# A change to a kernel

A Trainium2 kernel in raw Bass. Each change is traced through the code before it is run; then its result is given, and at the end why.

## The inputs

From the reference program:

~~~python
kernel_name = 'mk_perceiver_d4_seqx_r4_c9b012'
~~~

The reference program's inputs, by name, type and shape:

~~~text
x: float32 [32, 32, 256]
ctx_768: float32 [32, 257, 192]
L0_xattn_Wq: float32 [256, 256]
L0_xattn_bq: float32 [256]
L0_xattn_Wk: float32 [192, 256]
L0_xattn_bk: float32 [256]
L0_xattn_Wv: float32 [192, 256]
L0_xattn_bv: float32 [256]
L0_xattn_Wo: float32 [256, 256]
L0_xattn_bo: float32 [256]
L0_attn_Wq: float32 [256, 256]
L0_attn_Wk: float32 [256, 256]
L0_attn_Wv: float32 [256, 256]
L0_attn_Wo: float32 [256, 256]
L0_attn_Wqp: float32 [256, 256]
L0_attn_Wkp: float32 [256, 256]
L0_attn_lambda_raw: float32 [16]
L0_ffn_gate_w: float32 [256, 8]
L0_ffn_gate_b: float32 [8]
L0_ffn_w1: float32 [8, 256, 1024]
L0_ffn_b1: float32 [8, 1024]
L0_ffn_w2: float32 [8, 1024, 256]
L0_ffn_b2: float32 [8, 256]
L1_xattn_Wq: float32 [256, 256]
L1_xattn_bq: float32 [256]
L1_xattn_Wk: float32 [192, 256]
L1_xattn_bk: float32 [256]
L1_xattn_Wv: float32 [192, 256]
L1_xattn_bv: float32 [256]
L1_xattn_Wo: float32 [256, 256]
L1_xattn_bo: float32 [256]
L1_attn_w_qkv: float32 [256, 768]
L1_attn_w_out: float32 [256, 256]
L1_attn_b_out: float32 [256]
L1_attn_gamma: float32 [256]
L1_attn_beta: float32 [256]
L1_ffn_gate: float32 [256, 16]
L1_ffn_W1: float32 [16, 256, 512]
L1_ffn_b1: float32 [16, 512]
L1_ffn_W2: float32 [16, 512, 256]
L1_ffn_b2: float32 [16, 256]
L2_xattn_Wq: float32 [256, 512]
L2_xattn_Wk: float32 [192, 512]
L2_xattn_Wv: float32 [192, 512]
L2_xattn_Wo: float32 [512, 256]
L2_xattn_bo: float32 [256]
L2_attn_attention_mask: int32 [4, 512]
L2_attn_ln_attn_g: float32 [256]
L2_attn_ln_attn_b: float32 [256]
L2_attn_Wq: float32 [256, 256]
L2_attn_bq: float32 [256]
L2_attn_Wk: float32 [256, 256]
L2_attn_bk: float32 [256]
L2_attn_Wv: float32 [256, 256]
L2_attn_bv: float32 [256]
L2_attn_ln_conv_g: float32 [256]
L2_attn_ln_conv_b: float32 [256]
L2_attn_conv_w: float32 [256, 64, 4]
L2_attn_conv_b: float32 [256]
L2_attn_ln_boom_g: float32 [256]
L2_attn_ln_boom_b: float32 [256]
L2_attn_Wb: float32 [1024, 256]
L2_attn_bb: float32 [1024]
L2_attn_Wu: float32 [256, 1024]
L2_attn_bu: float32 [256]
L2_ffn_Wr: float32 [256, 8]
L2_ffn_br: float32 [8]
L2_ffn_W1: float32 [8, 256, 256]
L2_ffn_b1: float32 [8, 256]
L2_ffn_W2: float32 [8, 256, 256]
L2_ffn_b2: float32 [8, 256]
L3_xattn_Wq: float32 [256, 256]
L3_xattn_bq: float32 [256]
L3_xattn_Wk: float32 [192, 256]
L3_xattn_bk: float32 [256]
L3_xattn_Wv: float32 [192, 256]
L3_xattn_bv: float32 [256]
L3_attn_Wq: float32 [256, 16, 16]
L3_attn_Wk: float32 [256, 16, 16]
L3_attn_Wv: float32 [256, 16, 16]
L3_attn_Wout: float32 [16, 16, 256]
L3_ffn_qw: float32 [256, 256]
L3_ffn_qb: float32 [256]
L3_ffn_kw: float32 [256, 64]
L3_ffn_kb: float32 [64]
L3_ffn_vw: float32 [256, 64]
L3_ffn_vb: float32 [64]
L3_ffn_ow: float32 [256, 256]
L3_ffn_ob: float32 [256]
L3_ffn_gate_w: float32 [256, 8]
L3_ffn_w1: float32 [8, 256, 512]
L3_ffn_w2: float32 [8, 512, 256]
L3_ffn_norm1_w: float32 [256]
L3_ffn_norm2_w: float32 [256]
~~~

## The kernel

This version passes the check below. Parts that the changes do not touch are left out, as marked.

~~~python
from collections import namedtuple
from contextlib import ExitStack, contextmanager, nullcontext
import numpy as np
import concourse.bass as bass
from concourse import mybir
F32, F32R = mybir.dt.float32, mybir.dt.float32r
ALU = mybir.AluOpType
ACT = mybir.ActivationFunctionType
AX = mybir.AxisListType
ds = bass.ds
P = 128
B, S, D = 32, 32, 256
T = B * S
NT = T // P
BT = P // S
DC = D // P
LK, DK = 257, 192
LP = LK + LK % 2
BANK = 512
LN_EPS = 1e-5
RMS_EPS = 1e-6
NEG = -1.0e30
# ... lines 23 to 42 left out
    out["down8"] = np.tile(8 - np.arange(8), (P, 1)).astype(f)
    out["down16"] = np.tile(16 - np.arange(16), (P, 1)).astype(f)
    out["steps"] = np.tile((P * np.arange(NT)).astype(f), (P, 1))
    out["firsts"] = np.tile((P * np.arange(most_blocks(16, 3) + 1)).astype(f), (P, 1))
    out["spare"] = (np.arange(most_blocks(16, 3))[None, :] * P + p[:, None] + 1 - first_result()).astype(f)
    out["row"] = np.tile(np.arange(P).astype(f), (P, 1))
    out["targets"] = (1 + np.arange(3 * NT)[None, :] * P + p[:, None]).astype(f)
    out["eps"] = np.tile(np.array([LN_EPS, RMS_EPS, LN_EPS ** 2], f), (P, 1))
# ... lines 51 to 62 left out
    turned = np.zeros((B, 2 * P, LK), c.dtype)
    turned[:, 0:DK], turned[:, DK] = c.transpose(0, 2, 1), 1.0
    turned = turned.reshape(NT, BT, 2, P, LK).transpose(3, 0, 2, 1, 4)
# ... lines 66 to 129 left out
    def moe(gate, bias, b1, b2, tiled=True):
# ... lines 131 to 151 left out
def stage(k, names):
    k.stages += 1
    sems = {n: k.nc.alloc_semaphore(name=f"{n}_{k.stages}") for n in names.split()}
    clear_retired(k)
    with k.nc.Block() as block:
        yield block, namedtuple("Semaphores", sems)(**sems)
    k.retired = list(sems.values())
# ... lines 159 to 163 left out
def buffers(k, dtype=F32, **shapes):
    with ExitStack() as ctx:
        k.buffers += 1
        made = {n: ctx.enter_context(k.nc.sbuf_tensor(f"{n}_{k.buffers}", list(s), dtype)) for n, s in shapes.items()}
        yield namedtuple("Buffers", made)(**made)
def fetch_weights(k, sp):
    i = k.fetched
    if i < min(k.fetch_to, len(k.order)):
        k.fetched += 1
        name = k.order[i]
        width = held(k.fields[name])
        sp.dma_start(k.store[:, i % 2, 0:width], k.packed[name][:, 0:width]).then_inc(k.weights_loaded[i % 2], 16)
FIELDS = "wq wk wv wo bq bk bv bo wqp wkp lam gamma gamma2 beta conv cb g1 b1 g2 b2 g3 b3 gate gb"
FAR = ("ctx_turned", "ctx_rows", "ctx_tails")
# ... lines 178 to 182 left out
    views, at = {}, 0
# ... lines 184 to 194 left out
    return Weights(at=(k.weights_loaded[i % 2], 16 * (i // 2 + 1)), **views)
def place(k, name, wanted):
    at = 0
# ... lines 198 to 202 left out
def keep_awake(k, bank, n):
    for _ in range(n):
        k.nc.tensor.matmul(bank, k.ident, k.consts[:, 0:bank.shape[1]], start=True, stop=True)
def spread(ap, n, axis):
    shape = list(ap.shape)
    return ap.unsqueeze(axis).broadcast_to(shape[:axis] + [n] + shape[axis:])
# ... lines 209 to 213 left out
        def _(sp):
            for pair in range(NT // 2):
                sp.dma_start(k.x[:, 2 * pair:2 * pair + 2, :], k.in_x[:, 2 * pair:2 * pair + 2, :]).then_inc(x_loaded[pair], 16)
            sp.dma_start(k.consts[:], k.in_const).then_inc(s.consts_loaded, 16)
            fetch_weights(k, sp)
            sp.wait_ge(s.consts_loaded, 16)
        @block.scalar
        def _(act):
            act.wait_ge(s.consts_loaded, 16)
            nc.scalar.activation(k.warm[:], k.eps[:, 0:1], ACT.Sqrt)
        @block.vector
        def _(dve):
            for t in range(NT):
                dve.wait_ge(x_loaded[t // 2], 16)
                nc.vector.bn_stats(k.stats[:, t, :], k.x[:, t, :]).then_inc(s.noted, 1)
            for t in range(NT):
                dve.wait_ge(s.noted, t + 1)
                nc.vector.bn_aggr(k.mv[:, t, :], k.stats[:, t, :])
def load_early(k, sp, s, early, ahead=()):
# ... lines 233 to 251 left out
def prepare(k, src, z, ht=None, padded=None, jobs=(), token_major=(), gain=None, shift=None, w_at=None,
# ... lines 253 to 264 left out
    total = {e: owner.count(e) for e in ("act", "dve")}
    rank = [owner[:n].count(owner[n]) for n in range(len(units))]
    BANKS = 4
# ... lines 268 to 292 left out
        def _(sp):
            load_early(k, sp, s, early, ahead)
            if diagonal is not None:
                sp.wait_ge(s.diagonal_cleared, 2)
                for q in range(2):
                    sp.wait_ge(*taken(len(units) - 2 + q, 0))
                spread_values(k, sp, *diagonal, 0, s.values_kept)
# ... lines 300 to 553 left out
        def _(pe):
            for t in range(NT):
                for c in range(DC):
                    last = nc.tensor.transpose(k.ps[:, t // 2, (t % 2) * D + c * P:(t % 2) * D + (c + 1) * P],
                                               src[:, c, t * P:(t + 1) * P], k.ident)
                if t % 2:
                    last.then_inc(s.turned, 1)
        @block.scalar
        def _(act):
            nc.scalar.activation(k.warm[:], k.eps[:, 0:1], ACT.Sqrt)
        @block.vector
        def _(dve):
            def note(q):
                dve.wait_ge(s.added, q + 1)
                for t in range(2 * q, 2 * q + 2):
                    nc.vector.bn_stats(k.stats[:, t, :], dst[:, t, :]).then_inc(s.noted, 1)
            for q in range(NT // 2):
                dve.wait_ge(s.turned, q + 1)
                nc.vector.tensor_tensor(dst[:, 2 * q:2 * q + 2, :], adds[:, 2 * q:2 * q + 2, :],
                                        k.ps[:, q, :].rearrange("p (t d) -> p t d", d=D), ALU.add).then_inc(s.added, 1)
                if q:
                    note(q - 1)
            note(NT // 2 - 1)
            for t in range(NT):
                dve.wait_ge(s.noted, t + 1)
                nc.vector.bn_aggr(k.mv[:, t, :], k.stats[:, t, :])
def cross_attention(k, w, qt, given, clamp=None):
    nc = k.nc
    KB, VB, OB, SB, TB = 0, 2, 3, 4, 0
    TAIL, ONE = 2 * P, 16
# ... lines 584 to 887 left out
            def note(group):
                dve.wait_ge(s.y_added, group + 1)
                nc.vector.bn_stats(k.stats[:, group, :], k.x[:, group, :]).then_inc(s.noted, 1)
            def settle(group):
                dve.wait_ge(s.noted, group + 1)
                nc.vector.bn_aggr(k.mv[:, group, :], k.stats[:, group, :])
# ... lines 894 to 946 left out
def absorbed_attention(k, w, qt, given, rows):
# ... lines 948 to 950 left out
    SB, TB, CB, UB, QB, XB = 0, 2, 3, 4, 5, 7
# ... lines 952 to 962 left out
        def _(sp):
            with sp.Fori(0, B // 2 - 1) as it:
                for par in range(2):
                    n = 2 * it + par
                    sp.wait_ge(s.ctx_low, n + 1)
                    sp.wait_ge(s.ctx_split, n + 1)
                    sp.dma_start(given.c[:, par], k.ctx[ds(n + 2, 1)].rearrange("a p c l -> (a p) c l")).then_inc(ctx_loaded[par], 16)
                    sp.wait_ge(s.u_done, n + 1)
                    sp.dma_start(given.rows[:, par].unsqueeze(1), rows[:, ds(n + 2, 1)]).then_inc(rows_loaded[par], 16)
# ... lines 972 to 1202 left out
            def note(group):
                dve.wait_ge(s.y_added, group + 1)
                nc.vector.bn_stats(k.stats[:, ds(group, 1), :].rearrange("p a n -> p (a n)"),
                                   k.x[:, ds(group, 1), :].rearrange("p a d -> p (a d)")).then_inc(s.noted, 1)
            def settle(group):
                dve.wait_ge(s.noted, group + 1)
                nc.vector.bn_aggr(k.mv[:, group, :], k.stats[:, group, :])
# ... lines 1210 to 1252 left out
def self_attention(k, w, sets, kx, v, vx, into, causal=False, relu=False, scale=0.25, after=None):
    nc = k.nc
    SB, TB, PB, OB, YB = 0, 4, 5, 6, 7
    ONE = 16
# ... lines 1257 to 1268 left out
        return sum(len(spreads(engine, j)) for j in range(i + 1))
# ... lines 1270 to 1282 left out
        def _(sp):
            if len(sets) == 1:
                spread_values(k, sp, v, vx, 1, s.values_kept)
# ... lines 1286 to 1520 left out
def phase_features(k, w, qk, ph, amp, sn, cs, diagonal):
# ... lines 1522 to 1525 left out
    with stage(k, names) as (block, s), \
            buffers(k, f=[P, 2, DC, T], rms=[P, 2, 2, P], heads=[P, 4, 8, 16], eps=[P, 1], half=[P, 1], lam=[P, 2, DC]) as b:
        @block.gpsimd
        def _(pool):
            for g in range(4):
                rows = slice(g * 32, (g + 1) * 32)
                nc.gpsimd.tensor_copy(b.heads[rows].rearrange("p q h d -> p (q h) d"),
                                      spread(k.ident[rows, rows], 16, 2)).then_inc(s.heads_set, 1)
            pool.wait_ge(s.heads_set, 4)
            clear_diagonal(k, *diagonal, s.diagonal_cleared)
        @block.sync
        def _(sp):
            for half, kept in enumerate((s.kept0, s.kept1)):
                sp.wait_ge(s.diagonal_cleared, half + 2)
                spread_values(k, sp, *diagonal, half, kept)
# ... lines 1541 to 1628 left out
        def _(pe):
            def sums(u):
# ... lines 1631 to 1654 left out
def gate(k, w, n_exp, top, kind, comb, comb_t):
    nc = k.nc
    E = n_exp
    CAP = int(1.25 * T * top / E)
    W = NT * E
    down = k.down8 if E == 8 else k.down16
    mm_name = "step exp_done mask_ready spread_done comb_ready turned"
    with stage(k, mm_name) as (block, s), \
# ... lines 1663 to 1665 left out
        def _(pe):
            if kind in ("sequence", "capacity"):
                pe.wait_ge(s.mask_ready, 1)
                flat = b.mask[:].rearrange("p t e -> p (t e)")
# ... lines 1670 to 1683 left out
        def _(act):
            if kind != "sequence":
                act.wait_ge(s.step, EXP_AT[kind])
                nc.scalar.activation(b.pr[:], b.pr[:], ACT.Exp,
                                     scale=-1.0 if kind == "capacity" else 1.0).then_inc(s.exp_done, 1)
            if comb_t is not None:
                act.wait_ge(s.turned, 1)
                nc.scalar.copy(comb_t[:].rearrange("e (a n) -> e a n", a=2), k.ps[0:E, 2:4, :])
        @block.vector
        def _(dve):
            steps = [0]
            def step(ins):
                steps[0] += 1
                ins.then_inc(s.step, 1)
                dve.wait_ge(s.step, steps[0])
            def over_experts(a):
                return spread(a[:], E, 2)
            dve.wait_ge(*w.at)
            logits = k.ps[:, 6, 0:W].rearrange("p (t e) -> p t e", e=E)
# ... lines 1703 to 1746 left out
            if kind == "capacity":
                step(nc.vector.tensor_tensor(b.pr[:], b.pr[:], over_experts(b.rs), ALU.mult))
                dve.wait_ge(s.spread_done, 1)
                ranks = k.ps[:, 1, 0:W].rearrange("p (t e) -> p t e", e=E)
# ... lines 1751 to 1755 left out
def ffn(k, w, n_exp, hid, w1, w2, func, comb, comb_t, into, b1=None, row_bias=None, also=None, raw=None):
    nc = k.nc
    HC = hid // P
    RING = 4
# ... lines 1760 to 1764 left out
    with stage(k, names) as (block, s), \
# ... lines 1766 to 1772 left out
        def slot(j, h):
# ... lines 1774 to 1791 left out
        def _(pe):
            def hidden(it, j, h):
                if h == 0 and j % 2 == 0:
                    pe.wait_ge(s.w1_split, 2 * it + j // 2 + 1)
                pe.wait_ge(s.g_ready, chunk(it, j, h) + 1)
                for t, (p1, p2) in enumerate(TERMS):
                    for c in range(DC):
                        mm = nc.tensor.matmul(k.ps[:, slot(j, h), :], r.w1[:, j // 2, p1, c, h * P:(h + 1) * P],
                                              r.x[:, p2, c, (j % 2) * 512:(j % 2 + 1) * 512],
                                              start=t == 0 and c == 0, stop=t == 2 and c == DC - 1)
                mm.then_inc(s.h_done, 1)
            def outputs(it, j, h):
# ... lines 1804 to 1895 left out
        def _(dve):
# ... lines 1897 to 1931 left out
            def note(it, j):
                for t in range(4):
                    tile = j % 2 * 4 + t
                    dve.wait_ge(s.y_free, 4 * (4 * it + j) + t + 1 + 4)
                    nc.vector.bn_stats(k.stats[:, tile, :], into[:, tile, :]).then_inc(s.noted, 1)
                for t in range(4):
                    tile = j % 2 * 4 + t
                    dve.wait_ge(s.noted, tile + 1)
                    nc.vector.bn_aggr(k.mv[:, tile, :], k.stats[:, tile, :])
# ... lines 1941 to 1958 left out
def mixture(k, w, n_exp, hid, top, kind, w1, w2, func, b1, into, finish=None):
    nc = k.nc
    E, HC = n_exp, hid // P
    CAP = int(1.25 * T * top / E)
    W = NT * E
    NB = most_blocks(E, top)
    NC = NB + NB % 2
    down = k.down8 if E == 8 else k.down16
    XB, HB, YB, IB = 0, 2, 6, 2
# ... lines 1968 to 1970 left out
    with stage(k, names) as (block, s), \
            buffers(k, l=[P, NT, E], r=[P, NT, E], eq=[P, NT, E], pick=[P, top, NT, E], pr=[P, NT, E],
                    own=[P, top, NT, E], m=[P, NT], m1=[P, NT], sm=[P, NT], rs=[P, NT], total=[P, E], over=[P, E, NT],
                    count=[P, E], end=[P, E], slot=[P, NT, E], valid=[P, NT, E], held=[P, top, NT], lost=[P, top, NT],
# ... lines 1975 to 1982 left out
        w1_loaded, w2_loaded = [s.w1_loaded0, s.w1_loaded1], [s.w2_loaded0, s.w2_loaded1]
# ... lines 1984 to 1986 left out
        def hidden_bank(par, h):
            return k.ps[:, HB + (h % 4 if HC >= 4 else 2 * par + h), 0:P]
# ... lines 1989 to 2028 left out
        def _(pe):
# ... lines 2030 to 2036 left out
            spare = k.ps[:, HB + 3, 0:D]
# ... lines 2038 to 2040 left out
            flat = r_.mask[:].rearrange("p t e -> p (t e)")
# ... lines 2042 to 2059 left out
            def hidden(n, par, turns, first):
# ... lines 2061 to 2069 left out
            def outputs(n, par, turns, first):
                pe.wait_ge(w2_loaded[par], 16 * (turns + 1))
                if not first:
                    pe.wait_ge(s.y_ready, n - 1)
                for h in range(HC):
                    pe.wait_ge(s.g_ready, n * HC + h + 1)
                    mm = nc.tensor.matmul(k.ps[:, YB + par, 0:D], b.g[:, par, h, :], b.w2[:, par, h, :],
                                          start=h == 0, stop=h == HC - 1)
                mm.then_inc(s.y_done, 1)
# ... lines 2079 to 2084 left out
            def biases():
                for t in range(NT):
                    bank = k.ps[:, HB + t // 2, t % 2 * D:(t % 2 + 1) * D]
# ... lines 2088 to 2107 left out
        def _(act):
            def body(n, par, turns):
                if b1 is not None:
                    act.wait_ge(b1_loaded[par], 16 * (turns + 1))
                for h in range(HC):
                    act.wait_ge(s.h_done, n * HC + h + 1)
                    if b1 is not None:
                        nc.scalar.activation(b.g[:, par, h, :], hidden_bank(par, h), func,
                                             bias=b.b1[:, par, h:h + 1]).then_inc(s.g_ready, 1)
                    else:
                        nc.scalar.activation(b.g[:, par, h, :], hidden_bank(par, h), func).then_inc(s.g_ready, 1)
            nc.scalar.copy(r_.ones[:], k.ones)
            nc.scalar.copy(r_.before[:], k.before).then_inc(s.rounded, 1)
# ... lines 2121 to 2130 left out
            act.wait_ge(sent[0], 16 * ((NB + 1) // 2))
            act.wait_ge(sent[1], 16 * (NB // 2))
            for t in range(1, NT, 2):
                act.dma_start(b.back[:, t], result_rows(t)).then_inc(returned[t], 16)
            if finish is not None:
                for t in range(NT):
                    act.wait_ge(s.summed, (t // 2 * 2) * top + 2 * top - 1 + t % 2)
# ... lines 2138 to 2141 left out
                    if t % 4 == 3:
                        act.wait_ge(s.squared, t + 1)
                        nc.scalar.activation(fin.root[:, t - 3:t + 1], fin.mean[:, t - 3:t + 1], ACT.Sqrt,
                                             bias=k.eps[:, 1:2]).then_inc(s.rooted, 1)
        @block.gpsimd
        def _(pool):
            def gather(n):
                nc.gpsimd.indirect_dma_start(b.x[:, n % 4, :], None, k.rows,
                                             bass.IndirectOffsetOnAxis(ap=u.token[:, n:n + 1], axis=0)).then_inc(x_loaded[n % 4], 16)
# ... lines 2151 to 2164 left out
        def _(dve):
            steps = [0]
            def step(ins):
                steps[0] += 1
                ins.then_inc(s.step, 1)
                dve.wait_ge(s.step, steps[0])
            def over_experts(a):
                return spread(a[:], E, 2)
# ... lines 2173 to 2175 left out
            logits = k.ps[:, 6, 0:W].rearrange("p (t e) -> p t e", e=E)
# ... lines 2177 to 2183 left out
            left, best = f.l, f.m1
            for n in range(top):
# ... lines 2186 to 2194 left out
                if n < top - 1:
                    step(nc.vector.scalar_tensor_tensor(f.r[:], f.pick[:, n], NEG, left[:], ALU.mult, ALU.add))
                    left = f.r
            dve.sem_inc(s.mask_ready, 1)
            dve.wait_ge(s.ranks_done, 1)
            ranks = k.ps[:, 1, 0:W].rearrange("p (t e) -> p t e", e=E)
            by_tile = k.ps[:, 7, 0:W].rearrange("p (t e) -> p e t", e=E)
# ... lines 2202 to 2227 left out
            for n in range(top):
                nc.vector.tensor_tensor(r_.hot[:, n], spread(k.row, NT, 1), spread(f.lo[:, n], P, 2),
                                        ALU.is_equal).then_inc(s.hot_ready, 1)
# ... lines 2231 to 2234 left out
            dve.sem_inc(s.experts_ready, 1)
# ... lines 2236 to 2265 left out
            def body(n, par, turns, first=False, last=False):
# ... lines 2267 to 2270 left out
                dve.wait_ge(s.y_done, n + 1)
                nc.vector.tensor_copy(b.y[:, par, :], k.ps[:, YB + par, 0:D]).then_inc(s.y_ready, 1)
            if b1 is not None:
                dve.wait_ge(s.comb_turned, 1)
                mask = k.tile8 if E == 8 else k.head8[:, 24:32]
# ... lines 2276 to 2285 left out
            for pair in range(0, NT, 2):
                if b1 is not None:
                    dve.wait_ge(s.bias_done, pair + 2)
                for n in range(top):
                    for t in (pair, pair + 1):
                        if n == 0:
                            dve.wait_ge(returned[t], 16)
                        else:
                            dve.wait_ge(s.summed, pair * top + 2 * n - 1 + t - pair)
                        sofar = into[:, t, :]
                        if n == 0 and b1 is not None:
                            sofar = k.ps[:, HB + t // 2, t % 2 * D:(t % 2 + 1) * D]
                        nc.vector.scalar_tensor_tensor(into[:, t, :], b.back[:, t, n, :], f.share[:, n, t:t + 1], sofar,
                                                       ALU.mult, ALU.add).then_inc(s.summed, 1)
                if finish is None:
                    for t in (pair, pair + 1):
                        dve.wait_ge(s.summed, pair * top + 2 * top - 1 + t - pair)
                        nc.vector.bn_stats(k.stats[:, t, :], into[:, t, :]).then_inc(s.noted, 1)
            if finish is None:
                for t in range(NT):
                    dve.wait_ge(s.noted, t + 1)
                    nc.vector.bn_aggr(k.mv[:, t, :], k.stats[:, t, :])
            if finish is not None:
                def scale(t):
                    if t % 4 == 0:
                        dve.wait_ge(s.rooted, t // 4 + 1)
                        nc.vector.reciprocal(fin.inverse[:, t:t + 4], fin.root[:, t:t + 4]).then_inc(s.inverted, 1)
                        dve.wait_ge(s.inverted, t // 4 + 1)
                    nc.vector.scalar_tensor_tensor(into[:, t, :], into[:, t, :], fin.inverse[:, t:t + 1], finish,
                                                   ALU.mult, ALU.mult).then_inc(s.scaled, 1)
                dve.wait_ge(s.summed, NT * top)
                scale(0)
                for t in range(NT):
                    if t + 1 < NT:
# ... lines 2320 to 2325 stand in the diff
    with stage(k, "conv_done") as (block, s):
        @block.tensor
        def _(pe):
            pe.wait_ge(*w.at)
            for m in range(DC):
                for half in range(2):
                    for j in range(taps):
                        mm = nc.tensor.matmul(k.ps[:, 2 * m + half, :], w.conv[:, m, j, :],
                                              hp[:, m, half * 16:(half + 1) * 16, j:j + S], start=j == 0, stop=j == taps - 1)
                    mm.then_inc(s.conv_done, 1)
        @block.scalar
        def _(act):
            for t in range(NT):
                nc.scalar.activation(once[:, t, :], twice[:, t, :], ACT.Copy, scale=k.std2[:, t:t + 1])
            for q in (0, 2):
                act.wait_ge(s.conv_done, q + 1)
                nc.scalar.activation(ct[:, q // 2, 0:512], k.ps[:, q, :], ACT.Identity, bias=w.cb[:, q // 2:q // 2 + 1])
        @block.vector
        def _(dve):
            for q in (1, 3):
                dve.wait_ge(s.conv_done, q + 1)
                nc.vector.tensor_scalar(ct[:, q // 2, 512:1024], k.ps[:, q, :], w.cb[:, q // 2:q // 2 + 1], None, ALU.add)
def pool_keys(k, q, key, v, into):
    nc = k.nc
    PAIRS = NT // 2
    with stage(k, "queries_averaged keys_ready keys_averaged values_ready added noted") as (block, s), \
# ... lines 2352 to 2365 left out
        def _(act):
            nc.scalar.activation(k.warm[:], k.eps[:, 0:1], ACT.Sqrt)
        @block.vector
        def _(dve):
# ... lines 2370 to 2373 left out
            def add(pair):
                dve.wait_ge(s.values_ready, pair + 1)
                tiles = into[:, 2 * pair:2 * pair + 2, :]
                nc.vector.tensor_tensor(tiles, tiles, b.values[:, 2 * pair:2 * pair + 2, :], ALU.add).then_inc(s.added, 1)
            def note(pair):
                dve.wait_ge(s.added, pair + 1)
                for t in range(2 * pair, 2 * pair + 2):
                    nc.vector.bn_stats(k.stats[:, t, :], into[:, t, :]).then_inc(s.noted, 1)
# ... lines 2382 to 2394 left out
            for t in range(NT):
                dve.wait_ge(s.noted, t + 1)
                nc.vector.bn_aggr(k.mv[:, t, :], k.stats[:, t, :])
def wide_cross_attention(k, w, ht, given, turned, rows):
    nc = k.nc
    SB, PB, UB, XB, OB, QB = 0, 1, 2, 3, 4, 5
    SLOTS, REST = 3, DK + 1 - P
    names = ("loaded0 loaded1 loaded2 cleared padded q_done q_ready scores_done max_ready probs_ready tail_spread "
             "rsum_ready turned pt_ready u_done u_ready u_turned ut_ready o_done added noted")
    with stage(k, names) as (block, s), \
# ... lines 2405 to 2408 left out
        def _(sp):
            for i in range(NT - SLOTS):
                slot = i % SLOTS
                sp.wait_ge(s.u_done, i + 1)
                sp.dma_start(given.c0[:, slot], turned[:, i + SLOTS, 0]).then_inc(loaded[slot], 16)
                sp.dma_start(given.c1[:, slot], turned[0:REST, i + SLOTS, 1]).then_inc(loaded[slot], 16)
                sp.dma_start(given.rows[:, slot], rows[:, i + SLOTS]).then_inc(loaded[slot], 16)
        @block.gpsimd
        def _(pool):
            nc.gpsimd.memset(b.pb[:], 0.0).then_inc(s.cleared, 1)
            nc.gpsimd.memset(b.u[:, DK + 1:2 * P], 0.0).then_inc(s.padded, 1)
            nc.gpsimd.memset(b.u[:, DK:DK + 1], 1.0).then_inc(s.padded, 1)
        @block.tensor
        def _(pe):
# ... lines 2423 to 2430 left out
            def scores(i):
                slot = i % SLOTS
                if i >= SLOTS:
                    pe.wait_ge(loaded[slot], 48 * (i // SLOTS))
# ... lines 2435 to 2442 left out
            def turn_probs(i):
# ... lines 2444 to 2446 left out
                nc.tensor.transpose(k.ps[:, PB, 2 * P:3 * P], b.pb[:], k.ident).then_inc(s.turned, 1)
            def weighted_context(i):
                slot = i % SLOTS
# ... lines 2450 to 2463 left out
            def outputs(i):
                pe.wait_ge(s.ut_ready, i + 1)
                for c in range(2):
                    mm = nc.tensor.matmul(k.ps[:, OB, 0:D], b.ut[:, c, :], w.wv[:, c, :], start=c == 0, stop=c == 1)
                mm.then_inc(s.o_done, 1)
# ... lines 2469 to 2483 left out
        def _(act):
            def take_queries(i):
                act.wait_ge(s.q_done, i + 1)
                nc.scalar.activation(b.q0[:, i % 2, :], k.ps[:, QB + i % 2, 0:P], ACT.Identity, bias=given.bqk[:, 0:1])
                nc.scalar.activation(b.q1[:, i % 2, :], k.ps[0:REST, QB + i % 2, P:2 * P], ACT.Identity,
                                     bias=given.bqk[0:REST, 1:2]).then_inc(s.q_ready, 1)
            def exponentials(i):
                act.wait_ge(s.max_ready, i + 1)
                nc.scalar.activation(b.p[:], k.ps[:, SB, 0:LK], ACT.Exp, bias=b.nmax[:, 0:1],
                                     accum_out=b.sums[:, i % 2:i % 2 + 1]).then_inc(s.probs_ready, 1)
# ... lines 2494 to 2510 left out
        def _(dve):
            def maxima(i):
                dve.wait_ge(s.scores_done, i + 1)
                nc.vector.tensor_reduce(b.nmax[:], k.ps[:, SB, 0:LK], AX.X, ALU.max, negate=True).then_inc(s.max_ready, 1)
            def spread_tails(i):
                dve.wait_ge(s.probs_ready, i + 1)
                nc.vector.tensor_scalar(b.pb[:, 0:BT], k.seq4, b.p[:, 2 * P:LK], None, ALU.mult).then_inc(s.tail_spread, 1)
                nc.vector.reciprocal(b.rsum[:, i % 2:i % 2 + 1], b.sums[:, i % 2:i % 2 + 1]).then_inc(s.rsum_ready, 1)
            def take_turned(i):
                dve.wait_ge(s.turned, i + 1)
# ... lines 2521 to 2524 left out
            def add(i):
                dve.wait_ge(s.o_done, i + 1)
                nc.vector.tensor_tensor(k.x[:, i, :], k.x[:, i, :], k.ps[:, OB, 0:D], ALU.add).then_inc(s.added, 1)
            def note(i):
                dve.wait_ge(s.added, i + 1)
                nc.vector.bn_stats(k.stats[:, i, :], k.x[:, i, :]).then_inc(s.noted, 1)
            def settle(i):
                dve.wait_ge(s.noted, i + 1)
                nc.vector.bn_aggr(k.mv[:, i, :], k.stats[:, i, :])
            maxima(0)
            dve.wait_ge(s.cleared, 1)
# ... lines 2536 to 2551 left out
def build(nc, args, packed, fields, order):
    k = Core()
    k.nc, k.stages, k.buffers, k.retired = nc, 0, 0, []
# ... lines 2555 to 2559 left out
    with ExitStack() as ctx:
        def sb(name, *shape):
            return ctx.enter_context(nc.sbuf_tensor(f"{name}_sb", list(shape), F32))
        k.x = sb("x", P, NT, D)
        k.z = sb("z", P, NT, D)
        k.ht = sb("ht", P, DC, T)
        k.store = sb("store", P, 2, max(held(fields[name]) for name in order))
        k.consts = sb("consts", P, int(k.in_const.shape[1]))
        k.stats, k.mv, k.warm = sb("stats", P, NT, 6), sb("mv", P, NT, 2), sb("warm", P, 1)
        k.std2 = sb("std2", P, NT)
        made, at = constants(), 0
# ... lines 2571 to 2573 left out
        k.ident, k.head8, k.seq4, k.causal, k.first = (
            made[n] for n in ("ident", "head8", "seq4", "causal", "first"))
        k.before, k.ones, k.down8, k.down16, k.mean = (made[n] for n in ("before", "ones", "down8", "down16", "mean"))
        k.eps = made["eps"]
# ... lines 2578 to 2580 left out
        k.steps, k.firsts, k.spare = (made[n] for n in ("steps", "firsts", "spare"))
        k.row, k.targets, k.dump = made["row"], made["targets"], first_result()
        k.rows = nc.dram_tensor("rows", (T, D), F32).ap()
        k.values = nc.dram_tensor("values", (T, 16 * 17), F32).ap()
        k.results = nc.dram_tensor("results", (k.dump + 3 * T, D), F32).ap()
        k.ps = ctx.enter_context(nc.psum_tensor("ps", [P, 8, BANK], F32))
# ... lines 2587 to 2597 left out
        for name in order:
# ... lines 2599 to 2610 left out
            if name in ("L0_xattn", "L1_xattn"):
                with buffers(k, qt=[P, DC, T], c=[P, 3, 2, LP], t0=[P, B], t1=[DK - P, B], vt=[P, NT, 16, 17]) as b:
                    prepare(k, k.x, k.z, jobs=[(b.qt, w.wq, w.bq, 0.25)], w_at=w.at,
                            early=[(b.t0[:], k.ctx_t0), (b.t1[:], k.ctx_t1)] + [(b.c[:, n], k.ctx[n]) for n in range(3)],
                            clear_early=[b.vt[:]], known=True)
                    cross_attention(k, w, b.qt, b, clamp=1.0e4 if name == "L1_xattn" else None)
            if name in ("L1_attn", "L3_attn", "L3_gqa"):
                with buffers(k, qt=[P, DC, T], kt=[P, DC, T], v=[P, NT, 16, 17], vx=[P, NT, BT, 4, 4, 17],
                             kx=[P, 2, 1, DC, 4, P]) as b:
                    prepare(k, k.x, k.z, jobs=[(b.qt, w.wq, w.bq, 1.0), (b.kt, w.wk, w.bk, 1.0)],
                            token_major=[(b.v, w.wv, w.bv)], w_at=w.at, known=True, diagonal=(b.v, b.vx))
                    self_attention(k, w, [(b.qt, b.kt)], b.kx, b.v, b.vx, k.x if name == "L3_attn" else k.z,
                                   causal=name == "L3_attn", relu=name == "L1_attn",
                                   after={"L1_attn": "added", "L3_gqa": "turned"}.get(name))
            if name == "L0_attn":
                with buffers(k, qk=[P, 2, DC, T], v=[P, NT, 16, 17], vx=[P, NT, BT, 4, 4, 17], far=[P, 4, DC, T]) as b:
                    ph, amp = b.far[:, 0:2], b.far[:, 2:4]
                    prepare(k, k.x, k.z, jobs=[(b.qk[:, 0], w.wq, None, 1.0), (b.qk[:, 1], w.wk, None, 1.0),
                                               (ph[:, 0], w.wqp, None, 1.0), (ph[:, 1], w.wkp, None, 1.0)],
                            token_major=[(b.v, w.wv, None)], w_at=w.at, known=True)
                    with buffers(k, sn=[P, 2, DC, T], cs=[P, 2, DC, T]) as f:
                        phase_features(k, w, b.qk, ph, amp, f.sn, f.cs, (b.v, b.vx))
                        kx = b.far[:].rearrange("p u c t -> p (u c t)")[:, 0:2 * 3 * DC * 4 * P].rearrange(
                            "p (s m c h t) -> p s m c h t", s=2, m=3, c=DC, h=4)
                        self_attention(k, w, [(t[:, 0], t[:, 1]) for t in (b.qk, f.sn, f.cs)], kx, b.v, b.vx, k.x, causal=True)
            if name in ("L0_ffn", "L1_ffn", "L2_ffn", "L3_ffn"):
                n_exp, hid, top, kind, func = {
                    "L0_ffn": (8, 1024, 2, "softmax", ACT.Gelu), "L1_ffn": (16, 512, 3, "masked", ACT.Relu),
                    "L2_ffn": (8, 256, 2, "sequence", ACT.Gelu), "L3_ffn": (8, 512, 2, "capacity", ACT.Gelu)}[name]
                biased = name != "L3_ffn"
                w1, w2 = args[f"{name}_w1"], args[f"{name}_w2"]
                if name in SPARSE:
                    if biased:
                        prepare(k, k.x, k.z, ht=k.ht, known=True, w_at=w.at, logits=w.gate)
                    b1 = place(k, name, "b1") if biased else None
# ... lines 2646 to 2657 stand in the diff
                turned, rows, tails = (place(k, name, field) for field in FAR)
                turned = turned.rearrange("p (i c j l) -> p i c j l", i=NT, c=2, j=BT)
                rows = rows.rearrange("p (i j h d) -> p i j h d", i=NT, j=BT, h=2)
                with buffers(k, qk=[P, DC, DK + 1], bqk=[P, DC], c0=[P, 3, BT, LK], c1=[DK + 1 - P, 3, BT, LK],
                             rows=[P, 3, BT, 2, DK], tails=[P, NT, DK]) as b:
                    given = []
                    for n in range(3):
                        given += [(b.c0[:, n], turned[:, n, 0], k.context_ahead[n]),
                                  (b.c1[:, n], turned[0:DK + 1 - P, n, 1], k.context_ahead[n]),
                                  (b.rows[:, n], rows[:, n], k.context_ahead[n])]
                    given.insert(3, (b.tails[:].rearrange("p i d -> p (i d)"), tails, k.context_ahead[0]))
                    prepare(k, k.x, k.z, ht=k.ht, w_at=w.at, fold=(w.wq, w.wk, w.bq, b.qk[:], b.bqk, 1.0 / 16),
                            ahead=given, known=True)
                    wide_cross_attention(k, w, k.ht, b, turned, rows)
            if name == "L2_attn":
                pad = w.conv.shape[2] - 1
                with buffers(k, hn=[P, NT, D]) as b:
                    with buffers(k, hp=[P, DC, B, S + pad], ct=[P, DC, T]) as f:
                        prepare(k, k.x, b.hn, padded=f.hp[:, :, :, pad:], gain=w.g1, shift=w.b1, w_at=w.at, known=True, once=True,
# ... lines 2677 to 2679 left out
                    with buffers(k, raw1=[P, DC, 1024], raw2=[P, 1024 // P, D]) as raw:
                        w1, w2 = args["L2_boom_w1"], args["L2_boom_w2"]
                        with buffers(k, q=[P, NT, 16, 17], key=[P, NT, 16, 17], v=[P, NT, 16, 17]) as f:
# ... lines 2683 to 2692 left out
def kernel(**inputs):
# ... lines 2694 to 2715 left out
    args = {n: nc.dram_tensor(f"in_{n}", a.shape, mybir.dt.from_np(a.dtype), kind="ExternalInput").ap()
            for n, a in arrays.items()}
    args["out_0"] = nc.dram_tensor("out_0", (P, NT, D), F32, kind="ExternalOutput").ap()
# ... lines 2719 to 2721 left out
~~~

## The check

Each version is built for the chip and then run in the instruction-level simulator with its race detector on. The run must end, and the outputs must be finite and agree with the reference within bounds. A version can fail by a data race, a semaphore race, a deadlock, NaN or inf, wrong values, a read of memory that it has not written, or a refusal by the build. The simulator fills memory that was never written with NaN and refuses most reads of bytes that still belong to an earlier tile.

## Change 1, to the kernel above

~~~diff
--- before.py
+++ after.py
@@ -2320,6 +2320,232 @@
                         scale(t + 1)
                     dve.wait_ge(s.scaled, t + 1)
                     nc.vector.tensor_tensor(k.x[:, t, :], k.x[:, t, :], into[:, t, :], ALU.add).then_inc(s.finished, 1)
+def by_sequence(k, w, n_exp, hid, w1, w2, func, htx, into):
+    nc = k.nc
+    E, HC, TOP, RING = n_exp, hid // P, 2, 4
+    W = NT * E
+    NB = (B * TOP + E * (BT - 1)) // BT
+    HB, YB = 2, 6
+    names = ("step rounded mask_ready ranks_done experts_ready places_ready seqs_done seqs_ready bias_ready turned turned_ready "
+             "cleared scaled w1_loaded0 w1_loaded1 w1_loaded2 w1_loaded3 w2_loaded0 w2_loaded1 w2_loaded2 w2_loaded3 "
+             "x_pool x_act h_done g_ready y_done added summed y_added noted")
+    with stage(k, names) as (block, s), \
+            buffers(k, l=[P, NT, E], r=[P, NT, E], eq=[P, NT, E], pick=[P, TOP, NT, E], m=[P, NT], first=[P, 1],
+                    total=[P, E], over=[P, E, NT], count=[P, E], end=[P, E], past=[P, NB, E], of=[P, NB], slot=[P, NT, E],
+                    own=[P, TOP, NT, E], at=[P, TOP, NT], places=[P, NB * BT], is_expert=[P, NB, E],
+                    terms=[P, NB, HC, E], bias=[P, NB, HC], turned=[E, T]) as f, \
+            buffers(k, F32R, mask=[P, NT, E], hot=[P, TOP, NT, NB * BT], ids=[P, NT, 2], ones=[P, P], before=[P, P]) as r_, \
+            buffers(k, mybir.dt.int32, expert=[P, NB], seq=[1, NB * BT]) as u, \
+            buffers(k, w1=[P, RING, DC, hid], w2=[P, RING, HC, D], x=[P, 2, DC, P], g=[P, 2, HC, P], sums=[P, DC, S + T]) as b:
+        w1_loaded = [s.w1_loaded0, s.w1_loaded1, s.w1_loaded2, s.w1_loaded3]
+        w2_loaded = [s.w2_loaded0, s.w2_loaded1, s.w2_loaded2, s.w2_loaded3]
+        def hidden_bank(n, h):
+            return k.ps[:, HB + n % 2 * HC + h, 0:P]
+        def positions(engine, n):
+            return nc.values_load_multi_w_load_instructions(u.seq[0:1, n * BT:(n + 1) * BT], engines=(engine,),
+                                                            min_val=0, max_val=B)[1]
+        @block.sync
+        def _(sp):
+            sp.wait_ge(s.experts_ready, 1)
+            for n in range(NB):
+                e = sp.value_load(u.expert[0:1, n:n + 1], min_val=0, max_val=E - 1)
+                if n >= RING:
+                    sp.wait_ge(s.h_done, (n - RING + 1) * HC)
+                sp.dma_start(b.w1[:, n % RING], w1[ds(e, 1)].rearrange("a p c n -> (a p) c n")).then_inc(w1_loaded[n % RING], 16)
+                if n >= RING:
+                    sp.wait_ge(s.y_done, n - RING + 1)
+                sp.dma_start(b.w2[:, n % RING], w2[ds(e, 1)].rearrange("a p h d -> (a p) h d")).then_inc(w2_loaded[n % RING], 16)
+                if n == RING - 1:
+                    fetch_weights(k, sp)
+        @block.tensor
+        def _(pe):
+            def hidden(n):
+                pe.wait_ge(w1_loaded[n % RING], 16 * (n // RING + 1))
+                pe.wait_ge(s.x_pool, 2 * (n + 1))
+                pe.wait_ge(s.x_act, 2 * (n + 1))
+                if n >= 2:
+                    pe.wait_ge(s.g_ready, HC * (n - 1))
+                for h in range(HC):
+                    for c in range(DC):
+                        mm = nc.tensor.matmul(hidden_bank(n, h), b.w1[:, n % RING, c, h * P:(h + 1) * P], b.x[:, n % 2, c, :],
+                                              start=c == 0, stop=c == DC - 1)
+                    mm.then_inc(s.h_done, 1)
+            def outputs(n):
+                pe.wait_ge(w2_loaded[n % RING], 16 * (n // RING + 1))
+                if n >= 2:
+                    pe.wait_ge(s.added, BT * (n - 1))
+                for c in range(DC):
+                    for h in range(HC):
+                        if c == 0:
+                            pe.wait_ge(s.g_ready, HC * n + h + 1)
+                        mm = nc.tensor.matmul(k.ps[:, YB + n % 2, c * P:(c + 1) * P], b.w2[:, n % RING, h, c * P:(c + 1) * P],
+                                              b.g[:, n % 2, h, :], start=h == 0, stop=h == HC - 1)
+                mm.then_inc(s.y_done, 1)
+            spare = k.ps[:, HB + 3, 0:D]
+            keep_awake(k, spare, 6)
+            pe.wait_ge(s.rounded, 3)
+            pe.wait_ge(s.mask_ready, 1)
+            flat = r_.mask[:].rearrange("p t e -> p (t e)")
+            nc.tensor.matmul(k.ps[:, 1, 0:W], r_.ones[:], flat, start=True, stop=True)
+            nc.tensor.matmul(k.ps[:, 0, 0:W], r_.before[:], flat, start=True, stop=False)
+            for t in range(NT - 1):
+                mm = nc.tensor.matmul(k.ps[:, 0, (t + 1) * E:W], r_.ones[:], spread(r_.mask[:, t, :], NT - 1 - t, 1),
+                                      start=False, stop=t == NT - 2)
+            mm.then_inc(s.ranks_done, 1)
+            for t in range(NT):
+                for n in range(TOP):
+                    mm = nc.tensor.matmul(k.ps[0:E, HB + t // 4, t % 4 * P:(t % 4 + 1) * P], f.pick[:, n, t, :], k.first,
+                                          start=n == 0, stop=n == TOP - 1)
+            mm.then_inc(s.turned, 1)
+            keep_awake(k, spare, 6)
+            for n in range(TOP):
+                pe.wait_ge(s.places_ready, n + 1)
+                for t in range(NT):
+                    mm = nc.tensor.matmul(k.ps[0:2, YB + 1, 0:NB * BT], r_.ids[:, t, :], r_.hot[:, n, t, :],
+                                          start=n == 0 and t == 0, stop=n == TOP - 1 and t == NT - 1)
+            mm.then_inc(s.seqs_done, 1)
+            keep_awake(k, spare, 4)
+            pe.wait_ge(s.turned_ready, 1)
+            pe.wait_ge(s.seqs_ready, 1)
+            hidden(0)
+            for n in range(NB):
+                if n + 1 < NB:
+                    hidden(n + 1)
+                outputs(n)
+            for t in range(NT):
+                bank = k.ps[:, (HB + t) % 8, 0:D]
+                if t == 0:
+                    pe.wait_ge(s.g_ready, HC * NB)
+                if t == 0:
+                    pe.wait_ge(s.added, BT * NB)
+                for c in range(DC):
+                    nc.tensor.matmul(bank[:, c * P:(c + 1) * P], f.turned[:, t * P:(t + 1) * P], w.b2[0:E, c * P:(c + 1) * P],
+                                     start=True, stop=False)
+                    mm = nc.tensor.matmul(bank[:, c * P:(c + 1) * P], b.sums[:, c, S + t * P:S + (t + 1) * P], k.ident,
+                                          start=False, stop=True)
+                mm.then_inc(s.summed, 1)
+        @block.scalar
+        def _(act):
+            def gather(n):
+                seqs = positions(mybir.EngineType.Activation, n)
+                if n >= 2:
+                    act.wait_ge(s.h_done, HC * (n - 1))
+                for j in range(2, BT):
+                    nc.scalar.copy(b.x[:, n % 2, :, j * S:(j + 1) * S], htx[:, :, ds(seqs[j] * S, S)]).then_inc(s.x_act, 1)
+            act.wait_ge(s.turned, 1)
+            nc.scalar.copy(f.turned[:].rearrange("e (a n) -> e a n", a=2), k.ps[0:E, HB:HB + 2, :]).then_inc(s.turned_ready, 1)
+            nc.scalar.activation(k.warm[:], k.eps[:, 0:1], func)
+            act.wait_ge(s.cleared, 1)
+            act.wait_ge(s.seqs_ready, 1)
+            gather(0)
+            gather(1)
+            act.wait_ge(s.bias_ready, 1)
+            for n in range(NB):
+                if n >= 2:
+                    act.wait_ge(s.y_done, n - 1)
+                for h in range(HC):
+                    act.wait_ge(s.h_done, HC * n + h + 1)
+                    nc.scalar.activation(b.g[:, n % 2, h, :], hidden_bank(n, h), func,
+                                         bias=f.bias[:, n, h:h + 1]).then_inc(s.g_ready, 1)
+                if n + 2 < NB:
+                    gather(n + 2)
+            nc.scalar.activation(k.warm[:], k.eps[:, 0:1], ACT.Sqrt)
+        @block.gpsimd
+        def _(pool):
+            nc.gpsimd.memset(htx[:, :, 0:S], 0.0).then_inc(s.cleared, 1)
+            nc.gpsimd.memset(b.sums[:].rearrange("p c t -> p (c t)"), 0.0).then_inc(s.cleared, 1)
+            pool.wait_ge(s.cleared, 2)
+            pool.wait_ge(s.seqs_ready, 1)
+            for n in range(NB):
+                seqs = positions(mybir.EngineType.Pool, n)
+                if n >= 2:
+                    pool.wait_ge(s.h_done, HC * (n - 1))
+                for j in range(2):
+                    nc.gpsimd.tensor_copy(b.x[:, n % 2, :, j * S:(j + 1) * S], htx[:, :, ds(seqs[j] * S, S)]).then_inc(s.x_pool, 1)
+        @block.vector
+        def _(dve):
+            steps = [0]
+            def step(ins):
+                steps[0] += 1
+                ins.then_inc(s.step, 1)
+                dve.wait_ge(s.step, steps[0])
+            def over_experts(a):
+                return spread(a[:], E, 2)
+            step(nc.vector.tensor_reduce(f.first[:], k.first, AX.X, ALU.add))
+            nc.vector.tensor_scalar(r_.ones[:], k.ones, f.first[:, 0:1], None, ALU.mult).then_inc(s.rounded, 1)
+            nc.vector.tensor_scalar(r_.before[:], k.before, f.first[:, 0:1], None, ALU.mult).then_inc(s.rounded, 1)
+            for n in range(2):
+                ins = nc.vector.tensor_scalar(r_.ids[:, :, n], k.targets[:, 0:NT], float(S - 1), f.first[:, 0:1], ALU.add, ALU.mult)
+            ins.then_inc(s.rounded, 1)
+            nc.vector.tensor_scalar(f.places[:], k.row[:, 0:NB * BT], float(S), None, ALU.mult).then_inc(s.scaled, 1)
+            dve.wait_ge(*w.at)
+            logits = k.ps[:, 6, 0:W].rearrange("p (t e) -> p t e", e=E)
+            step(nc.vector.tensor_tensor(f.l[:], logits, spread(w.gb, NT, 1), ALU.add))
+            left = f.l
+            for n in range(TOP):
+                step(nc.vector.tensor_reduce(f.m[:], left[:], AX.X, ALU.max))
+                step(nc.vector.tensor_tensor(f.eq[:], left[:], over_experts(f.m), ALU.is_equal))
+                step(nc.vector.tensor_tensor(f.eq[:], f.eq[:], spread(k.down8, NT, 1), ALU.mult))
+                step(nc.vector.tensor_reduce(f.m[:], f.eq[:], AX.X, ALU.max))
+                step(nc.vector.tensor_tensor(f.pick[:, n], f.eq[:], over_experts(f.m), ALU.is_equal))
+                if n == 0:
+                    step(nc.vector.scalar_tensor_tensor(f.r[:], f.pick[:, n], NEG, left[:], ALU.mult, ALU.add))
+                    left = f.r
+            nc.vector.tensor_tensor(r_.mask[:], f.pick[:, 0], f.pick[:, 1], ALU.add).then_inc(s.mask_ready, 1)
+            dve.wait_ge(s.ranks_done, 1)
+            ranks = k.ps[:, 0, 0:W].rearrange("p (t e) -> p t e", e=E)
+            by_tile = k.ps[:, 1, 0:W].rearrange("p (t e) -> p e t", e=E)
+            step(nc.vector.tensor_reduce(f.total[:], by_tile, AX.X, ALU.add))
+            step(nc.vector.tensor_tensor(f.over[:], spread(f.total[:], NT, 2), spread(k.steps, E, 1), ALU.is_gt))
+            step(nc.vector.tensor_reduce(f.count[:], f.over[:], AX.X, ALU.add))
+            step(nc.vector.tensor_scalar(f.count[:], f.count[:], float(P), None, ALU.mult))
+            step(nc.vector.tensor_tensor_scan(f.end[:], k.ones[:, 0:E], f.count[:], 0.0, ALU.mult, ALU.add))
+            step(nc.vector.tensor_tensor(f.past[:], spread(f.end[:], NB, 1), spread(k.firsts[:, 0:NB], E, 2), ALU.is_le))
+            step(nc.vector.tensor_reduce(f.of[:], f.past[:], AX.X, ALU.add))
+            step(nc.vector.tensor_scalar(f.of[:], f.of[:], float(E - 1), None, ALU.min))
+            nc.vector.tensor_copy(u.expert[:], f.of[:]).then_inc(s.experts_ready, 1)
+            step(nc.vector.tensor_tensor(f.count[:], f.end[:], f.count[:], ALU.subtract))
+            step(nc.vector.tensor_tensor(f.slot[:], ranks, spread(f.count[:], NT, 1), ALU.add))
+            step(nc.vector.tensor_tensor(f.own[:], f.pick[:], spread(f.slot[:], TOP, 1), ALU.mult))
+            step(nc.vector.tensor_reduce(f.at[:], f.own[:], AX.X, ALU.add))
+            dve.wait_ge(s.scaled, 1)
+            for n in range(TOP):
+                nc.vector.tensor_tensor(r_.hot[:, n], spread(f.places[:], NT, 1), spread(f.at[:, n], NB * BT, 2),
+                                        ALU.is_equal).then_inc(s.places_ready, 1)
+            dve.wait_ge(s.seqs_done, 1)
+            nc.vector.tensor_scalar(u.seq[:], k.ps[0:1, YB + 1, 0:NB * BT], 1.0 / (S * S), None, ALU.mult).then_inc(s.seqs_ready, 1)
+            step(nc.vector.tensor_tensor(f.is_expert[:], spread(f.of[:], E, 2), spread(k.row[:, 0:E], NB, 1), ALU.is_equal))
+            step(nc.vector.tensor_tensor(f.terms[:], spread(f.is_expert[:], HC, 2), spread(w.b1.rearrange("p e h -> p h e"), NB, 1),
+                                         ALU.mult))
+            nc.vector.tensor_reduce(f.bias[:], f.terms[:], AX.X, ALU.add).then_inc(s.bias_ready, 1)
+            dve.wait_ge(s.cleared, 2)
+            dve.wait_ge(s.seqs_ready, 1)
+            for n in range(NB):
+                seqs = positions(mybir.EngineType.DVE, n)
+                dve.wait_ge(s.y_done, n + 1)
+                y = k.ps[:, YB + n % 2, 0:D].rearrange("p (c t) -> p c t", c=DC)
+                for j in range(BT):
+                    if n or j:
+                        dve.wait_ge(s.added, n * BT + j)
+                    tile = b.sums[:, :, ds(seqs[j] * S, S)]
+                    nc.vector.tensor_tensor(tile, tile, y[:, :, j * S:(j + 1) * S], ALU.add).then_inc(s.added, 1)
+            def note(t):
+                dve.wait_ge(s.y_added, t + 1)
+                nc.vector.bn_stats(k.stats[:, t, :], into[:, t, :]).then_inc(s.noted, 1)
+            def settle(t):
+                dve.wait_ge(s.noted, t + 1)
+                nc.vector.bn_aggr(k.mv[:, t, :], k.stats[:, t, :])
+            for t in range(NT):
+                bank = k.ps[:, (HB + t) % 8, 0:D]
+                dve.wait_ge(s.summed, t + 1)
+                nc.vector.scalar_tensor_tensor(into[:, t, :], bank, 1.0 / TOP, into[:, t, :], ALU.mult, ALU.add).then_inc(s.y_added, 1)
+                if t >= 1:
+                    note(t - 1)
+                if t >= 2:
+                    settle(t - 2)
+            note(NT - 1)
+            settle(NT - 2)
+            settle(NT - 1)
 def convolve(k, w, hp, ct, twice, once):
     nc = k.nc
     taps = w.conv.shape[2]
@@ -2646,12 +2872,9 @@
                     mixture(k, w, n_exp, hid, top, kind, w1, w2, func, b1, k.x if biased else k.z,
                             finish=None if biased else gain)
                     continue
-                with buffers(k, raw1=[P, DC, hid], raw2=[P, hid // P, D]) as raw:
-                    early = [(raw.raw1[:], w1[0]), (raw.raw2[:], w2[0])]
-                    prepare(k, k.x, k.z, ht=k.ht, early=early, known=True, w_at=w.at, logits=w.gate)
-                    with buffers(k, comb=[P, NT, n_exp], comb_t=[n_exp, T]) as b:
-                        gate(k, w, n_exp, top, kind, b.comb, b.comb_t)
-                        ffn(k, w, n_exp, hid, w1, w2, func, b.comb, b.comb_t, k.x, b1=w.b1.rearrange("p e h -> p (e h)"), raw=raw)
+                with buffers(k, htx=[P, DC, S + T]) as b:
+                    prepare(k, k.x, k.z, ht=b.htx[:, :, S:], known=True, w_at=w.at, logits=w.gate)
+                    by_sequence(k, w, n_exp, hid, w1, w2, func, b.htx, k.x)
             if name == "L3_gqa":
                 gain = w.gamma2
             if name == "L3_xattn":
~~~

### Trace

1. Hunks.
- Hunk 1 adds `by_sequence`: buffers `f`, `r_` (F32R), `u` (int32), `b`; PSUM banks 0, 1 (ranks), 2–5 (turned picks, hidden, `spare` = bank 5), 6–7 (logits, `seqs`, outputs), then all eight banks; new semaphores; new reads `w.b2`, `w.b1`, `w.gb`.
- Hunk 2 replaces `gate` and `ffn` for the non-sparse layer with `prepare(... ht=b.htx[:, :, S:])` and `by_sequence`; the early loads and `comb` go, with all waits of those two stages.

2. Sizes, for `L2_ffn`: E=8, hid=256, HC=2, W=64, NB=(64+24)//4=22, NB*BT=88. `hidden_bank` gives 2,3 for even n and 4,5 for odd n. `k.firsts` has `most_blocks(16,3)+1` columns; 3072 assignments need at least 24 blocks, so `0:22` fits. Space: `hot` 5.6 KiB, weights 16 KiB, `sums` and `htx` 8.25 KiB each, `turned` 4 KiB; the total cannot be formed.

3. `w.b2`: the printed `FIELDS` ends "gate gb" and holds `b1`, `g2 b2`, so the name exists. The packing under that name for this layer is left out.

4. Early PE writes against VectorE. The first `keep_awake` writes bank 5; VectorE reads bank 6 (logits) by `step`, before `mask_ready`. Ranks go to banks 1 and 0 after `mask_ready`; VectorE reads them after `ranks_done`. Bank 0 has one group: `start=True` on the `before` matmul over 0:64, the rest accumulate on written columns. These banks are disjoint.

5. Turned picks: `k.ps[0:E, HB + t // 4, ...]`, banks 2 and 3, groups of two in sequence; a later `start` clears bits, not data, and earlier groups are finished. `f.pick` is written by `step`s before the `mask` instruction, and PE waited `mask_ready`. ScalarE copies banks 2:4 after `turned`, while the second `keep_awake` is on bank 5. `hidden(0)` rewrites banks 2,3 only after `pe.wait_ge(s.turned_ready, 1)`.

6. Bank 7. The `seqs` matmuls write `k.ps[0:2, 7, 0:88]` after `places_ready`; VectorE reads after `seqs_done`; `outputs(1)` rewrites bank 7 after `pe.wait_ge(s.seqs_ready, 1)`. Bank 6 is rewritten by `outputs(0)`, long after the logits read.

7. Values. `f.first` is a per-partition sum of `k.first`; its contents are left out. `ids` = (1+128t+p+31)·first. For p=32q with weight w: (4t+q+1)·32·w. Dividing by `S*S`=1024 gives sequence+1 if w=32, i.e. a first row of a sequence holding 32 ones. With the same weight `ones` and `before` count 32 per sequence, matching `places` = row·32 and `steps` = 128·i. Sequence index s+1 times S lands at column S+32s of `htx`; empty places give 0, the cleared pad. `steps` has 8 thresholds 0..896, so total 1024 gives 8 blocks. Rows with weight 0 also set `hot` but contribute 0. The scheme is consistent.

8. Does `cleared` admit a wrong increment? GpSimd does `memset(htx[:, :, 0:S]).then_inc(s.cleared, 1)`, then `memset(b.sums...).then_inc(s.cleared, 1)`. ScalarE waits `act.wait_ge(s.cleared, 1)`. Both increments come from one queue. The Trainium skill, "PSUM — Partial Sum Buffer", calls the GpSimd queue strict FIFO; each core does its share of the first before the second, so value 1 comes from the pad memset. ScalarE also waits `seqs_ready`. Pool and VectorE wait for 2. The order holds, though it is one waiter on an intermediate value.

9. `x_pool`, `x_act`: two increments per block, PE waits 2(n+1). Could block n+1 increments fill the count? Same engine, in order; block n+2 waits `h_done` ≥ 2(n+1), i.e. `hidden(n)` done, which also frees `b.x[:, n % 2]`. Pool writes columns 0:64, ScalarE 64:128. Write after read is closed.

10. Hidden banks: `hidden(n)` waits `g_ready` ≥ 2(n−1), activations of block n−2 done. n=2 waits 2; n=21 waits 40. ScalarE reads bank h after `h_done` ≥ 2n+h+1 while PE writes the next h in another bank. `hidden(1)` writes bank 5 after `keep_awake` on the same engine. `b.g[:, n % 2]` is rewritten after `y_done` ≥ n−1, `outputs(n-2)` done.

11. Deadlock? PE: hidden(0), hidden(1), outputs(0), hidden(2). `hidden(2)` needs `x_act` ≥ 6 from `gather(2)`, issued after activations of block 0, waiting `h_done` ≥ 2: met. ScalarE block 2 needs `y_done` ≥ 1, issued before hidden(2). `outputs(2)` needs `added` ≥ 4, which needs `y_done` ≥ 1. Sync block 4 waits `h_done` ≥ 2 and `y_done` ≥ 1; `hidden(4)` follows outputs(2). `bias_ready` follows `seqs_ready` without PE. No cycle.

12. Weight ring: slot n%4 has its own semaphore; n=4 waits 32, and its DMA starts only after PE consumed the 16. n=21: slot 1, 96. `fetch_weights` writes the other half of `k.store`; with `ffn` gone `by_sequence` calls it once, and `ffn`'s call is left out.

13. Output banks: `outputs(n)` waits `added` ≥ 4(n−1), all four adds of block n−2. Groups c=0, c=1 are sequential in one bank, and `y_done` comes after both. Each add waits `added` ≥ 4n+j, so repeated `sums` tiles are ordered. `sums` was zeroed (`cleared` ≥ 2).

14. Final loop: banks 2,3,4,5,6,7,0,1, all distinct; t=0 waits `g_ready` ≥ 44 and `added` ≥ 88. Banks 0 and 1 were last read by VectorE `step`s before `places_ready`. Per c: `start=True` bias matmul ([8,128] against [8,128]), then `sums` against `ident`; c=1's start follows c=0's finish. VectorE reads after `summed`; `note` and `settle` wait `y_added`, `noted`.

15. VectorE neighbours. `r_.ids` columns 0 and 1 are disjoint; one increment on the last. `f.of` is written by `step` before its copy. `f.count` subtract reads `f.end` after `step`s. `u.seq` is read by VectorE after its own `seqs_ready` wait; `u.expert` by sync after `experts_ready`. `f.places` is guarded by `scaled`. `pe.wait_ge(s.rounded, 3)` needs all three. PE reads `w.b2` after VectorE's `wait_ge(*w.at)` through `mask_ready`. `k.warm` gets two ScalarE writes, far apart with waits between.

16. Registers and legality: `positions` loads 88 values per engine on three engines, and sync 22; the allocation is done in the builder and is not printed. The Trainium skill does not say how many registers exist. GpSimd touches only SBUF; each VectorE instruction has at most one PSUM input; F32R operands are produced by VectorE, widths 64, 56.. and 88 are even.

17. Weighing. No fault is certain. The riskiest accesses are ScalarE's read of the `htx` pad behind `act.wait_ge(s.cleared, 1)`, closed by GpSimd queue order and `seqs_ready`, and the reuse of bank 7, closed by `pe.wait_ge(s.seqs_ready, 1)`. Remaining risks are register pressure at build and the unprinted packing of `b1` and `b2`. The forecast is a pass.

Verdict before the run: it passes the check (chance of passing: 62 in 100).

### Result

The version passed the check. It also gave the right result on a Trainium2 chip.

## Why change 1 passed

A near version failed with a data race:

~~~text
PsumBankConflict: PSUM bank conflict (core 0): DVE READ(ps) and the earlier PE WRITE(ps) both use PSUM bank 2, partitions 0-31, and nothing orders them: the earlier instruction is PE instruction #9228 and engine DVE is only synchronized with PE instructions through #9224.
Prior Instruction I-18352 :  PE Matmult out=[dt.float32@ps_set+1408:[[4096, 128], [1, 128]]] in=[dt.float32@consts_sb_set:[[1116, 128], [1, 128]], dt.float32@sums_62_set+1216:[[2112, 128], [1, 128]]] start_tensor_calc=False stop_tensor_calc=True tile_size=(128, 128) tile_position=(0, 0)  update:S[summed_25]++1
[cut]
~~~

From that version to this one:

~~~diff
--- before.py
+++ after.py
@@ -2327,5 +2327,4 @@
     NB = (B * TOP + E * (BT - 1)) // BT
     HB, YB = 2, 6
-    OUT = (2, 3, 4, 5)
     names = ("step rounded mask_ready ranks_done experts_ready places_ready seqs_done seqs_ready bias_ready turned turned_ready "
              "cleared scaled w1_loaded0 w1_loaded1 w1_loaded2 w1_loaded3 w2_loaded0 w2_loaded1 w2_loaded2 w2_loaded3 "
@@ -2415,5 +2414,5 @@
                 outputs(n)
             for t in range(NT):
-                bank = k.ps[:, OUT[t // 2], t % 2 * D:(t % 2 + 1) * D]
+                bank = k.ps[:, (HB + t) % 8, 0:D]
                 if t == 0:
                     pe.wait_ge(s.g_ready, HC * NB)
@@ -2538,5 +2537,5 @@
                 nc.vector.bn_aggr(k.mv[:, t, :], k.stats[:, t, :])
             for t in range(NT):
-                bank = k.ps[:, OUT[t // 2], t % 2 * D:(t % 2 + 1) * D]
+                bank = k.ps[:, (HB + t) % 8, 0:D]
                 dve.wait_ge(s.summed, t + 1)
                 nc.vector.scalar_tensor_tensor(into[:, t, :], bank, 1.0 / TOP, into[:, t, :], ALU.mult, ALU.add).then_inc(s.y_added, 1)
~~~

The riskiest place is the closing loop, where PE has no wait on VectorE between tiles and VectorE reads tile t after `dve.wait_ge(s.summed, t + 1)` while PE already writes tile t+1. The line that keeps it right is `bank = k.ps[:, (HB + t) % 8, 0:D]`, on both engines: tiles 0 to 7 get banks 2, 3, 4, 5, 6, 7, 0, 1, one each.

The near version used `k.ps[:, OUT[t // 2], t % 2 * D:(t % 2 + 1) * D]`, so tiles 0 and 1 shared bank 2 in disjoint columns. The message's prior write has `ps_set+1408` = 2·512 + 256 + 128: bank 2, tile 1, c=1. Its `sums` input `+1216` = 1056 + 32 + 128 agrees. VectorE was synchronized through #9224, four matmuls before #9228, which matches the end of tile 0. The prior write itself raises `summed` for tile 1, and tile 1's read waits for that increment, so the unordered reader of bank 2 is tile 0's `scalar_tensor_tensor`.

The rule comes from the Trainium skill, "PSUM — Partial Sum Buffer": two engines on one bank and quadrant collide even at different addresses, so guards go by bank. The passing `mixture` also packs two tiles per bank, but there `dve.wait_ge(s.bias_done, pair + 2)` holds the read for the pair.

The trace in hindsight. The forecast was right. Step 14 decided it: eight distinct banks, each read after `summed`. Step 17 ranked other accesses as riskier. Two details are false, and neither changes the verdict. In step 2, `hot` holds 2·8·88 four-byte values per partition, 5632 bytes or 5.5 KiB, not 5.6 KiB. In step 17, `seqs_ready` does not help to order ScalarE's read of the `htx` pad: VectorE raises it before its own `dve.wait_ge(s.cleared, 2)`, and no wait before it depends on GpSimd, so `act.wait_ge(s.cleared, 1)` alone guards that read. Steps 2, 3, 7, 12 and 16 rested on left-out lines: `most_blocks`, the `b1` and `b2` packing, the contents of `k.first` (the weight 32 was inferred), the removed `fetch_weights` call, and register allocation. The build, the matching outputs and the chip run settle these doubts for these inputs. Step 8's wait on `cleared` at 1 raised no race.

To carry over. Where PE writes result tiles on the same quadrants of PSUM in a loop with no wait on the reader, list the bank of each tile: a tile that VectorE reads needs a bank of its own, or the read must wait until every tile sharing that bank is written.
